# A change to a kernel

A Trainium2 kernel in raw Bass. Each change is traced through the code before it is run; then its result is given, and at the end why.

## The inputs

The reference program's inputs, by name, type and shape:

~~~text
x: float32 [2, 256, 512]
ctx_4096: float32 [2, 512, 512]
L0_attn_Wq: float32 [512, 512]
L0_attn_Wk: float32 [512, 128]
L0_attn_Wv: float32 [512, 128]
L0_attn_Wo: float32 [512, 512]
L0_xattn_Wq: float32 [512, 512]
L0_xattn_bq: float32 [512]
L0_xattn_Wk: float32 [512, 512]
L0_xattn_bk: float32 [512]
L0_ffn_w_gate: float32 [1376, 512]
L0_ffn_w_up: float32 [1376, 512]
L0_ffn_w_down: float32 [512, 1376]
~~~

## The kernel

This version passes the check below. Parts that the changes do not touch are left out, as marked.

~~~python
from contextlib import ExitStack
import numpy as np
import concourse.bass as bass
from concourse import mybir
F32 = mybir.dt.float32
F32R = mybir.dt.float32r
F16 = mybir.dt.float16
BF16 = mybir.dt.bfloat16
ALU = mybir.AluOpType
ACT = mybir.ActivationFunctionType
AX = mybir.AxisListType
P = 128
B, T, D = 2, 256, 512
TT = B * T // P
KD = D // P
HEADS, KV, DH = 32, 8, 16
GROUP = HEADS // KV
NG = B * KV
CTX = 512
PT = CTX // P
INNER = 1376
IT = 11
LAST = INNER - (IT - 1) * P
QK = (HEADS + KV) * DH
QKV = QK + KV * DH
SLOT = 4 * DH
MASKED = -1.0e30
EPS = 1e-5
ROUND = 1.5 * 2.0 ** 23
INTER_SCALE = 1.0 / 16
def inner_rows(it):
    return P if it < IT - 1 else LAST
def decoder_layer(nc, x_d, ctx_d, ctxT_d, wqkv_d, wo_d, xwq_d, xwk_d, bq_d, bk_d,
                  gate_d, up_d, down_d, ident_d, mask_d, rope_d, out_d):
    stack = ExitStack()
    with stack:
        def sb(name, shape, dt=F32, where=stack):
            return where.enter_context(nc.sbuf_tensor(name, shape, dt))
        def sem(name):
            return stack.enter_context(nc.semaphore(name))
        x = sb("x", [P, TT, D])
        xn = sb("xn", [P, 2, D])
        xnT = sb("xnT", [P, KD, B * T])
        wqkv = sb("wqkv", [P, KD, QKV])
        wo = sb("wo", [P, KD, D])
        xwq = sb("xwq", [P, KD, D])
        xwk = sb("xwk", [P, KD, D])
        amat = sb("amat", [P, KD, D])
        raw = sb("raw", [P, IT * D])
        gate_q = sb("gate_q", [P, KD, INNER], BF16)
        up_q = sb("up_q", [P, KD, INNER], BF16)
# ... lines 52 to 63 left out
        cvec = sb("cvec", [P, KD + 1])
        vaug = sb("vaug", [P, TT, KV, 2 * DH])
        stat = sb("stat", [P, 2, 6])
        mv = sb("mv", [P, 2, 2])
# ... lines 68 to 75 left out
        rden = sb("rden", [P, 2, 2, GROUP])
        part = sb("part", [P, 3, 5])
        tot = sb("tot", [P, 3])
        scl = sb("scl", [P, 3])
        inv = sb("inv", [P, 3])
        out_scale = sb("out_scale", [P, 2])
        xr = sb("xr", [P, TT])
        xmx = sb("xmx", [P, TT])
        xnb = sb("xnb", [P, TT])
        xsum = sb("xsum", [P, TT])
        xrs = sb("xrs", [P, TT])
        ctx_tok0 = sb("ctx_tok0", [P, 2, D])
        ctx_tok = [ctx_tok0[:, :, :], xwq[:, 0:2, :]]
        ctx_cols = xwk
        down_q = wqkv[:, :, :].rearrange("p a b -> p (a b)").bitcast(BF16)[:, 0:IT * D]
        early = ExitStack()
        stk = sb("stk", [P, 2, HEADS + KV, 4, DH], F32, early)
# ... lines 93 to 96 left out
        late = ExitStack()
        ctxT, ctx_n = [None] * B, [None] * B
        ctxT[0] = sb("ctxT0", [P, KD, CTX], F32, late)
        ctx_n[0] = sb("ctx_n0", [P, PT, D], F32, late)
        sb("unused", [P, 2 * (HEADS + KV) * 4 * DH - 2 * KD * CTX], F32, late)
        gT = sb("gT", [P, KD, B * T], F32, late)
        xprob = sb("xprob", [P, 2, CTX], F32, late)
        xprobT = sb("xprobT", [P, 2, PT, P], F32, late)
        ctxT[1] = sb("ctxT1", [P, KD, CTX], F32, late)
        ctx_n[1] = sb("ctx_n1", [P, PT, D], F32, late)
        h_hi = sb("h_hi", [P, KD, B * T], F16, late)
        h_lo = sb("h_lo", [P, KD, B * T], F16, late)
        gate_s = sb("gate_s", [P, 2, T], F32, late)
        inter = sb("inter", [P, 2, T], F32, late)
        in_hi = sb("in_hi", [P, 3, T], F16, late)
        in_lo = sb("in_lo", [P, 3, T], F16, late)
        late.close()
        sb("shared_places", [P, 72 * 256])
        ps = stack.enter_context(nc.psum_tensor("ps", [P, 8, D], F32))
        x_in = [sem(f"x_in{t}") for t in range(TT)]
        ident_in = sem("ident_in")
        const_in, wqkv_in, xw_in, wo_in, raw_in = (
            sem("const_in"), sem("wqkv_in"), sem("xw_in"), sem("wo_in"), sem("raw_in"))
        ctxT_in, ctx_in = [sem(f"ctxT_in{b}") for b in range(B)], [sem(f"ctx_in{b}") for b in range(B)]
        m_placed = [sem("m_placed0"), sem("m_placed1")]
        out_stored = sem("out_stored")
        consts_set, bkbc_set, stack_set = sem("consts_set"), sem("bkbc_set"), sem("stack_set")
        dot_ready = sem("dot_ready")
        var_ready, rstd_ready, xn_ready = sem("var_ready"), sem("rstd_ready"), sem("xn_ready")
        xnT_ps, xnT_sb = sem("xnT_ps"), sem("xnT_sb")
        qkv_ps, rope_read, roped_ready, v_sb = (
            sem("qkv_ps"), sem("rope_read"), sem("roped_ready"), sem("v_sb"))
        hi_ready, lo_ready = sem("hi_ready"), sem("lo_ready")
        stT_ps, stT_act, stT_dve = sem("stT_ps"), sem("stT_act"), sem("stT_dve")
        side_full = [sem("side_full0"), sem("side_full1")]
        side_read = [sem("side_read0"), sem("side_read1")]
        u_ps, u_sb = sem("u_ps"), sem("u_sb")
        smax_ps, max_done, mT_ps, m_sb = sem("smax_ps"), sem("max_done"), sem("mT_ps"), sem("m_sb")
        sT_ps, exp_done, causal_done = sem("sT_ps"), sem("exp_done"), sem("causal_done")
        pv_ps, pv_sb, oT_ps, norm_done = sem("pv_ps"), sem("pv_sb"), sem("oT_ps"), sem("norm_done")
        abs_done, inv_ready, whole_ready, tern_ready = (
            sem("abs_done"), sem("inv_ready"), sem("whole_ready"), sem("tern_ready"))
        tot_ready, dve_step = sem("tot_ready"), sem("dve_step")
        xnb_ready, hT_hi = sem("xnb_ready"), sem("hT_hi")
        gate_ps, up_ps, gate_sb, inter_ready, in_hi_ready, in_lo_ready = (
            sem("gate_ps"), sem("up_ps"), sem("gate_sb"), sem("inter_ready"),
            sem("in_hi_ready"), sem("in_lo_ready"))
        down_ps, out_ready = sem("down_ps"), sem("out_ready")
        def bank(n, width=D):
            return ps[:, n, 0:width]
        def qkv_bank(t):
            return ps[:, 1 + 2 * (t % 2):3 + 2 * (t % 2), :].rearrange("p a b -> p (a b)")
        NST = 5
        def st_bank(s):
            return 5 + s % 3
        def st_evacuated(eng, s):
            if s >= 2 * NST:
                wait_side_read(eng, "st", s)
                return
            if s % 2 == 0:
                eng.wait_ge(stT_act, s // 2 + 1)
            else:
                eng.wait_ge(stT_dve, s // 2 + 1)
        def st_target(s):
            t, n = divmod(s, NST)
            if n < KV // 2:
                return qsT[t // 2][:, 4 * n:4 * n + 4, (t % 2) * P:(t % 2 + 1) * P]
            return ksT[:, 0:4, t * P:(t + 1) * P]
        def group(i):
            b, g = divmod(i, KV)
            return b, g, g // 2, 64 * (g % 2)
        def chunks(w):
            if w < 2:
                return [(P, k * INNER, INNER) for k in range(KD)]
            quarter = (IT - 1) * D // 4
            return [(P, k * quarter, quarter) for k in range(4)] + [(LAST, (IT - 1) * D, D)]
        def tern_target(w):
            return [gate_q[:, :, :].rearrange("p a b -> p (a b)"),
                    up_q[:, :, :].rearrange("p a b -> p (a b)"), down_q][w]
        CH = [0, 4, 8, 13]
        def norm_no(layer, t):
            return t if layer == 0 else TT + 4 * (t // 2) + 2 * (layer - 1) + t % 2
        BESIDE = {
            0: ([("pq", 2)], [("pk", 2)]),
            1: ([("lo", 2, 0), ("lo", 2, 1), ("st", 10)], [("pq", 3)]),
            2: ([("st", 11), ("part", 0)], [("pk", 3), ("lo", 3, 0)]),
            3: ([("lo", 3, 1), ("st", 12)], [("sum", 0), ("a", 0), ("tern", 0, 0)]),
            4: ([("st", 13)], [("a", 1), ("tern", 0, 1)]),
            5: ([("st", 14)], [("st", 15), ("tern", 0, 2)]),
            6: ([("st", 16)], [("st", 17), ("tern", 0, 3)]),
            7: ([("st", 18)], [("st", 19)]),
            8: ([], [("a", 2), ("abs", 1, 0)]),
            9: ([], [("a", 3), ("abs", 1, 1)]),
            10: ([], [("c",), ("abs", 1, 2)]),
            11: ([("dot",)], [("abs", 1, 3), ("part", 1)]),
            12: ([("cc", 0)], [("sum", 1), ("cc", 1), ("tern", 1, 0)]),
            13: ([("wo", 0)], [("wo", 1), ("n2", 0), ("tern", 1, 1)]),
            14: ([("xT", 1, 0)], [("n2", 1), ("xT", 1, 1), ("tern", 1, 2), ("tern", 1, 3)]),
            15: ([("g", 0, 0)], [("g", 0, 1)]),
            16: ([("xs", 0)], [("xs", 1), ("abs", 2, 0), ("abs", 2, 1)]),
            17: ([("xpT", 0)], [("xpT", 1), ("abs", 2, 2)]),
            18: ([("xo", 0)], [("xo", 1), ("n3", 0), ("abs", 2, 3), ("abs", 2, 4), ("part", 2)]),
            19: ([("n3", 1)], [("sum", 2), ("tern", 2, 0), ("tern", 2, 1)]),
        }
        UP_LOAD, DOWN_LOAD = 7, 14
        def beside(it, half):
            return BESIDE[it][half] if it in BESIDE else []
        AFTER = [("cc", 2), ("cc", 3), ("wo", 2), ("xT", 2, 0), ("tern", 2, 2), ("n2", 2), ("wo", 3), ("xT", 2, 1),
                 ("tern", 2, 3), ("tern", 2, 4), ("n2", 3),
                 ("ffn", 0), ("xT", 1, 2), ("ffn", 1), ("xT", 1, 3), ("ffn", 2), ("g", 1, 0), ("g", 1, 1),
                 ("ffn", 3), ("xs", 2), ("ffn", 4), ("xs", 3), ("xpT", 2), ("ffn", 5),
                 ("xo", 2), ("xpT", 3), ("n3", 2), ("ffn", 6), ("xo", 3), ("n3", 3), ("ffn", 7), ("ffn", 8),
                 ("xT", 2, 2), ("ffn", 9), ("xT", 2, 3), ("ffn", 10)] + [("ffn", n) for n in range(IT, 2 * IT + 1)]
        in_bank = ("pq", "pk", "st", "a", "c", "dot", "sum", "cc", "wo", "xT", "g", "xs", "xpT", "xo")
        side_at, used = {}, [0, 0]
        for it in range(NG + 4):
            for piece in beside(it, 0) + beside(it, 1):
                if piece[0] in in_bank:
                    side_at[piece] = (0, used[0])
                    used[0] += 1
        turn = 1
        for piece in AFTER:
            if piece[0] in in_bank:
                side_at[piece] = (turn, used[turn])
                used[turn] += 1
                turn = 1 - turn
        def side_bank(*piece):
            return ps[:, 6 + side_at[piece][0], :]
        def wait_side(eng, *piece):
            s, n = side_at[piece]
            eng.wait_ge(side_full[s], n + 1)
        def wait_side_read(eng, *piece):
            s, n = side_at[piece]
            eng.wait_ge(side_read[s], n + 1)
        def side_done(*piece):
            return side_read[side_at[piece][0]]
        block = stack.enter_context(nc.Block())
        @block.sync
        def _(sp):
            def load_x(t):
                b, q = divmod(t, 2)
                sp.dma_start(x[:, t, :], x_d[b, q * P:(q + 1) * P, :]).then_inc(x_in[t], 16)
            load_x(0)
            sp.dma_start(ident[:, :], ident_d).then_inc(ident_in, 16)
            for k in range(KD):
                sp.dma_start(wqkv[:, k, :], wqkv_d[k * P:(k + 1) * P, :]).then_inc(wqkv_in, 16)
            for t in range(1, TT):
                load_x(t)
            raw_k = raw[:, 0:KD * INNER].rearrange("p (k n) -> p k n", k=KD)
            sp.dma_start(raw_k, gate_d.rearrange("(k p) n -> p k n", p=P)).then_inc(raw_in, 16)
            sp.dma_start(xwq[:, :, :], xwq_d.rearrange("(k p) n -> p k n", p=P)).then_inc(xw_in, 16)
            sp.dma_start(xwk[:, :, :], xwk_d.rearrange("(k p) n -> p k n", p=P)).then_inc(xw_in, 16)
            sp.dma_start(wo[:, :, :], wo_d.rearrange("(k p) n -> p k n", p=P)).then_inc(wo_in, 16)
            def load_context(b):
                sp.dma_start(ctxT[b][:, :, :], ctxT_d[b].rearrange("(k p) n -> p k n", p=P)
                             ).then_inc(ctxT_in[b], 16)
                sp.dma_start(ctx_n[b][:, :, :], ctx_d[b].rearrange("(k p) n -> p k n", p=P)
                             ).then_inc(ctx_in[b], 16)
            def place_maxima(i):
                b, g, gp, base = group(i)
                sp.wait_ge(m_sb, i + 1)
                sp.wait_ge(smax_ps, i + 1)
                for q in range(2):
                    sp.dma_start(qsT[b][base:base + 1, 4 * gp:4 * gp + 4, q * P:(q + 1) * P].bitcast(F32),
                                 mT[GROUP * q:GROUP * q + GROUP, i % 2, :].bitcast(F32)
                                 ).then_inc(m_placed[i % 2], 16)
            for i in range(NG):
                place_maxima(i)
                if i == UP_LOAD:
                    for n in range(2 * NST, TT * NST):
                        wait_side(sp, "st", n)
                    load_context(0)
                    sp.wait_ge(tern_ready, CH[1])
                    sp.dma_start(raw_k, up_d.rearrange("(k p) n -> p k n", p=P)).then_inc(raw_in, 16)
                if i == DOWN_LOAD:
                    sp.wait_ge(tern_ready, CH[2])
                    sp.dma_start(raw[:, 0:(IT - 1) * D].rearrange("p (k n) -> p k n", k=IT - 1),
                                 down_d[0:(IT - 1) * P, :].rearrange("(k p) n -> p k n", p=P)
                                 ).then_inc(raw_in, 16)
                    sp.dma_start(raw[0:LAST, (IT - 1) * D:IT * D], down_d[(IT - 1) * P:INNER, :]
                                 ).then_inc(raw_in, 16)
            sp.wait_ge(sT_ps, NG)
            load_context(1)
            for t in range(TT):
                b, q = divmod(t, 2)
                sp.wait_ge(out_ready, t + 1)
                sp.dma_start(out_d[b, q * P:(q + 1) * P, :], x[:, t, :]).then_inc(out_stored, 16)
            sp.wait_ge(out_stored, 16 * TT)
        @block.gpsimd
        def _(pool):
            nc.gpsimd.memset(neghalf[:, :], -0.5).then_inc(consts_set, 1)
            nc.gpsimd.memset(ones[:, :], 1.0).then_inc(consts_set, 1)
            nc.gpsimd.memset(neground[:, :], -ROUND).then_inc(consts_set, 1)
            nc.gpsimd.memset(vaug[:, :, :, DH:2 * DH], 1.0).then_inc(consts_set, 1)
            pool.wait_ge(consts_set, 4)
            def root(n):
                pool.wait_ge(var_ready, n + 1)
                nc.gpsimd.tensor_tensor(rstd[:, n % 2:n % 2 + 1], veps[:, n % 2:n % 2 + 1],
                                        neghalf[:, :], ALU.pow).then_inc(rstd_ready, 1)
# ... lines 296 to 299 left out
            for s in range(2):
                nc.gpsimd.memset(stk[:, s, HEADS:HEADS + KV, 0, 0:1], -1.0).then_inc(stack_set, 1)
            for n in range(1, TT):
                root(n)
            pool.wait_ge(const_in, 16 * 4)
            pool.wait_ge(ident_in, 16)
            nc.gpsimd.tensor_copy(identb[:, :], ident[:, :]).then_inc(bkbc_set, 1)
# ... lines 307 to 311 left out
            def side(pieces):
                for piece in pieces:
                    if piece[0] in ("wo", "xo"):
                        root(norm_no(1 if piece[0] == "wo" else 2, piece[1]))
            for it in range(NG + 4):
                i = it - 2
# ... lines 318 to 326 left out
                side(beside(it, 0) + beside(it, 1))
            side(AFTER)
        @block.scalar
        def _(act):
            act.dma_start(rope[:, :, :, :], rope_d).then_inc(const_in, 16)
            act.dma_start(maskf[:, :], mask_d).then_inc(const_in, 16)
            act.dma_start(bqk[:, 0, :], bq_d).then_inc(const_in, 16)
            act.dma_start(bqk[:, 1, :], bk_d).then_inc(const_in, 16)
            def tile_T(t):
                act.wait_ge(xnT_ps, t + 1)
                nc.scalar.copy(xnT[:, :, t * P:(t + 1) * P],
                               bank(0).rearrange("p (k q) -> p k q", k=KD)).then_inc(xnT_sb, 1)
# ... lines 339 to 354 left out
            def stacks(t):
                for s in range(NST * t, NST * t + NST):
                    if s % 2 == 0:
                        act.wait_ge(stT_ps, s + 1)
                        nc.scalar.copy(st_target(s), bank(st_bank(s)).rearrange("p (a q) -> p a q", a=4)
                                       ).then_inc(stT_act, 1)
            def sum_abs(w, c):
                rows, at, n = chunks(w)[c]
                if c == 0:
                    act.wait_ge(raw_in, [16, 32, 64][w])
                    if w == 2:
                        act.wait_ge(v_sb, TT)
                nc.scalar.activation(tern_target(w)[0:rows, at:at + n], raw[0:rows, at:at + n], ACT.Abs,
                                     accum_out=part[0:rows, w, c:c + 1]).then_inc(abs_done, 1)
            def ternary(w, c):
                rows, at, n = chunks(w)[c]
                act.wait_ge(whole_ready, CH[w] + c + 1)
                act.wait_ge(abs_done, CH[w + 1])
                nc.scalar.activation(tern_target(w)[0:rows, at:at + n], raw[0:rows, at:at + n], ACT.Sign,
                                     bias=neground[0:rows, :]).then_inc(tern_ready, 1)
            def xattn_prob(t):
                act.wait_ge(xnb_ready, t + 1)
                if t >= 2:
                    wait_side(act, "xpT", t - 2)
                nc.scalar.activation(xprob[:, t % 2, :], side_bank("xs", t), ACT.Exp, bias=xnb[:, t:t + 1],
                                     scale=D ** -0.5, accum_out=xsum[:, t:t + 1]).then_inc(side_done("xs", t), 1)
            def ffn_gate(n):
                it = n % IT
                r = inner_rows(it)
                act.wait_ge(gate_ps, n + 1)
                if n >= 2:
                    act.wait_ge(inter_ready, n - 1)
                nc.scalar.mul(gate_s[0:r, n % 2, :], ps[0:r, 0 + n % 2, 0:T], INTER_SCALE).then_inc(gate_sb, 1)
            def ffn_high(n):
                r = inner_rows(n % IT)
                act.wait_ge(inter_ready, n + 1)
                if n >= 3:
                    act.wait_ge(down_ps, n - 2)
                nc.scalar.copy(in_hi[0:r, n % 3, :], inter[0:r, n % 2, :]).then_inc(in_hi_ready, 1)
            def side(pieces):
                for piece in pieces:
# ... lines 396 to 434 left out
                    elif kind == "xpT":
                        t = arg[0]
                        if t >= 2:
                            wait_side(act, "xo", t - 2)
                        nc.scalar.copy(xprobT[:, t % 2, :, :], side_bank(*piece).rearrange("p (k q) -> p k q", k=PT)
                                       ).then_inc(side_done(*piece), 1)
# ... lines 441 to 479 left out
        def _(dve):
            steps = [0]
            def link(ins):
                steps[0] += 1
                ins.then_inc(dve_step, 1)
                dve.wait_ge(dve_step, steps[0])
            def tile_of(n):
                return n if n < TT else 2 * ((n - TT) // 4) + n % 2
            def stats(n):
                s = n % 2
                link(nc.vector.bn_stats(stat[:, s, :], x[:, tile_of(n), :]))
                link(nc.vector.bn_aggr(mv[:, s, :], stat[:, s, :]))
                if n >= 2:
                    dve.wait_ge(rstd_ready, n - 1)
                nc.vector.tensor_scalar(veps[:, s:s + 1], mv[:, s, 1:2], EPS, None, ALU.add).then_inc(var_ready, 1)
            def normalise(n, transposed):
                s = n % 2
                dve.wait_ge(rstd_ready, n + 1)
                transposed()
                nc.vector.tensor_scalar(xn[:, s, :], x[:, tile_of(n), :], mv[:, s, 0:1], rstd[:, s:s + 1],
                                        ALU.subtract, ALU.mult).then_inc(xn_ready, 1)
# ... lines 501 to 530 left out
            def heads_low(t, e):
                dve.wait_ge(hi_ready, 2 * t + e + 1)
                r = roped[:, t % 2, :].rearrange("p (h d) -> p h d", d=DH)
                s = stk[:, t % 2, :, :, :]
                w = s.bitcast(F32R)
                if e == 0:
                    nc.vector.tensor_tensor(w[:, 0:HEADS, 3, :], r[:, 0:HEADS, :], s[:, 0:HEADS, 1, :],
                                            ALU.subtract).then_inc(lo_ready, 1)
                else:
                    nc.vector.tensor_tensor(w[:, HEADS:, 2, :], r[:, HEADS:, :], s[:, HEADS:, 1, :],
                                            ALU.subtract).then_inc(lo_ready, 1)
            def stacks(t):
                for s in range(NST * t, NST * t + NST):
                    if s % 2 == 1:
                        dve.wait_ge(stT_ps, s + 1)
                        nc.vector.tensor_copy(st_target(s), bank(st_bank(s)).rearrange("p (a q) -> p a q", a=4)
                                              ).then_inc(stT_dve, 1)
            link(nc.vector.memset(part[:, :, :], 0.0))
            for t in range(TT):
                dve.wait_ge(x_in[t], 16)
                stats(t)
                normalise(t, lambda: t >= 2 and dve.wait_ge(xnT_ps, t - 1))
            dve.wait_ge(const_in, 16 * 4)
            for t in range(2):
                rotate(t, 0)
# ... lines 556 to 563 left out
            def scale_of(w):
                wait_side(dve, "sum", w)
                nc.vector.tensor_scalar(scl[:, w:w + 1], side_bank("sum", w)[:, 0:1], 1.0 / (D * INNER), None,
                                        ALU.mult).then_inc(side_done("sum", w), 1)
                wait_side_read(dve, "sum", w)
                link(nc.vector.tensor_scalar(tot[:, w:w + 1], scl[:, w:w + 1], EPS, None, ALU.add))
                nc.vector.reciprocal(inv[:, w:w + 1], tot[:, w:w + 1]).then_inc(inv_ready, 1)
            def sum_parts(w):
                dve.wait_ge(abs_done, CH[w + 1])
                nc.vector.tensor_reduce(tot[:, w:w + 1], part[:, w, :], AX.X, ALU.add).then_inc(tot_ready, 1)
            def whole(w, c):
                dve.wait_ge(inv_ready, w + 1)
                rows, at, n = chunks(w)[c]
                v = raw[0:rows, at:at + n]
                nc.vector.tensor_scalar(v, v, inv[0:rows, w:w + 1], ROUND, ALU.mult, ALU.add
                                        ).then_inc(whole_ready, 1)
            def add_self(t):
                wait_side(dve, "wo", t)
                nc.vector.tensor_tensor(x[:, t, :], x[:, t, :], side_bank("wo", t), ALU.add
                                        ).then_inc(side_done("wo", t), 1)
                wait_side_read(dve, "wo", t)
                stats(norm_no(1, t))
            def before(layer, t):
                n = norm_no(layer, t) - 2
                if n >= TT:
                    wait_side(dve, "xT", 1 + (n - TT) % 4 // 2, tile_of(n))
                else:
                    dve.wait_ge(xnT_ps, n + 1)
            def cross_input(t):
                normalise(norm_no(1, t), lambda: before(1, t))
                dve.wait_ge(u_sb, 1)
                wait_side_read(dve, "dot")
                dve.wait_ge(xn_ready, norm_no(1, t) + 1)
                link(nc.vector.tensor_tensor_reduce(rope_tmp[:, 0:D], xn[:, norm_no(1, t) % 2, :], ubc[:, :], 1.0,
                                                    0.0, ALU.mult, ALU.add, xr[:, t:t + 1]))
                link(nc.vector.tensor_tensor(xr[:, t:t + 1], xr[:, t:t + 1], cvec[:, KD:KD + 1], ALU.add))
            def x_bias(t):
                c = slice(t, t + 1)
                wait_side(dve, "xs", t)
                link(nc.vector.tensor_reduce(xmx[:, c], side_bank("xs", t), AX.X, ALU.max))
                link(nc.vector.tensor_tensor(xmx[:, c], xmx[:, c], xr[:, c], ALU.add))
                link(nc.vector.tensor_tensor(xnb[:, c], xr[:, c], xmx[:, c], ALU.subtract))
                nc.vector.tensor_scalar(xnb[:, c], xnb[:, c], D ** -0.5, None, ALU.mult).then_inc(xnb_ready, 1)
            def add_cross(t):
                wait_side_read(dve, "xs", t)
                link(nc.vector.reciprocal(xrs[:, t:t + 1], xsum[:, t:t + 1]))
                wait_side(dve, "xo", t)
                nc.vector.scalar_tensor_tensor(out=x[:, t, :], in0=side_bank("xo", t), scalar=xrs[:, t:t + 1],
                                               in1=x[:, t, :], op0=ALU.mult, op1=ALU.add
                                               ).then_inc(side_done("xo", t), 1)
                wait_side_read(dve, "xo", t)
                stats(norm_no(2, t))
            def h_low(t):
                dve.wait_ge(hT_hi, t + 1)
                nc.vector.tensor_tensor(h_lo[:, :, t * P:(t + 1) * P],
                                        side_bank("xT", 2, t).rearrange("p (k q) -> p k q", k=KD),
                                        h_hi[:, :, t * P:(t + 1) * P], ALU.subtract
                                        ).then_inc(side_done("xT", 2, t), 1)
            def ffn(n):
                if n < B * IT:
                    r = inner_rows(n % IT)
                    dve.wait_ge(gate_sb, n + 1)
                    dve.wait_ge(up_ps, n + 1)
# ... lines 627 to 632 left out
                    nc.vector.tensor_tensor(in_lo[0:r, n % 3, :], inter[0:r, n % 2, :], in_hi[0:r, n % 3, :],
                                            ALU.subtract).then_inc(in_lo_ready, 1)
                if n and n % IT == 0:
                    b = n // IT - 1
                    dve.wait_ge(down_ps, n)
                    for q in range(2):
# ... lines 639 to 642 left out
            def side(pieces):
                for piece in pieces:
                    kind, arg = piece[0], piece[1:]
                    if kind == "pq":
                        rotate(arg[0], 0)
                    elif kind == "pk":
                        rotate(arg[0], 1)
                    elif kind == "lo":
                        heads_low(*arg)
                    elif kind == "st" and arg[0] % 2 == 1:
                        wait_side(dve, *piece)
                        nc.vector.tensor_copy(st_target(arg[0]), side_bank(*piece).rearrange("p (a q) -> p a q", a=4)
                                              ).then_inc(side_done(*piece), 1)
                    elif kind == "c":
                        wait_side(dve, *piece)
                        row = rope_tmp[:, 0:D].rearrange("p (k q) -> p k q", k=KD)
                        nc.vector.tensor_tensor(row, side_bank(*piece).rearrange("p (k q) -> p k q", k=KD),
                                                ident[:, :].unsqueeze(1).broadcast_to([P, KD, P]),
                                                ALU.mult).then_inc(side_done(*piece), 1)
                        wait_side_read(dve, *piece)
                        link(nc.vector.tensor_reduce(cvec[:, 0:KD], row, AX.X, ALU.add))
                    elif kind == "dot":
                        wait_side(dve, *piece)
                        nc.vector.tensor_copy(cvec[:, KD:KD + 1], side_bank(*piece)[:, 0:1]
                                              ).then_inc(side_done(*piece), 1)
                    elif kind == "part":
                        sum_parts(*arg)
                    elif kind == "sum":
                        scale_of(*arg)
                        if arg[0] == 2:
                            link(nc.vector.tensor_tensor(out_scale[:, 0:1], scl[:, 0:1], scl[:, 1:2], ALU.mult))
                            link(nc.vector.tensor_scalar(out_scale[:, 1:2], out_scale[:, 0:1], scl[:, 2:3],
                                                         1.0 / INTER_SCALE, ALU.mult, ALU.mult))
                    elif kind == "tern":
                        whole(*arg)
                    elif kind == "wo":
                        add_self(*arg)
                    elif kind == "n2":
                        cross_input(*arg)
                    elif kind == "xs":
                        x_bias(*arg)
                    elif kind == "xo":
                        add_cross(*arg)
                    elif kind == "n3":
                        normalise(norm_no(2, arg[0]), lambda: before(2, arg[0]))
                    elif kind == "xT" and arg[0] == 2:
                        h_low(arg[1])
                    elif kind == "ffn":
                        ffn(*arg)
            dve.wait_ge(consts_set, 4)
            for it in range(NG + 4):
                i = it - 1
                if 0 <= i < NG:
                    dve.wait_ge(mT_ps, i + 1)
                    if i >= 2:
# ... lines 698 to 718 left out
                                            AX.X, ALU.max).then_inc(max_done, 1)
                    nc.vector.tensor_reduce(mx[:, i % 2, 1, :],
                                            ps[:, 1:3, :].rearrange("p a (h k) -> p (a h) k", h=2),
                                            AX.X, ALU.max).then_inc(max_done, 1)
                side(beside(it, 1))
            side(AFTER)
        @block.tensor
        def _(pe):
            def transpose_tile(to, src):
                for k in range(KD):
                    mm = nc.tensor.transpose(to[:, k * P:(k + 1) * P], src[:, k * P:(k + 1) * P], ident[:, :])
                return mm
            def tile_T(t):
                pe.wait_ge(xn_ready, t + 1)
                if t >= 1:
                    pe.wait_ge(xnT_sb, t)
                transpose_tile(bank(0), xn[:, t % 2, :]).then_inc(xnT_ps, 1)
            def project(out, t, e):
                lo, hi = ((0, D), (D, QKV))[e]
                for k in range(KD):
                    if t == 0:
                        pe.wait_ge(wqkv_in, 16 * (k + 1))
                    mm = nc.tensor.matmul(out, xnT[:, k, t * P:(t + 1) * P], wqkv[:, k, lo:hi],
                                          start=(k == 0), stop=(k == KD - 1))
                return mm
            def stack_T(to, s):
                t = s // NST
                for a in range(4):
                    h = 8 * (s - NST * t) + 2 * a
                    mm = nc.tensor.transpose(to[:, a * P:(a + 1) * P],
                                             stk[:, t % 2, h:h + 2, :, :].rearrange("p h c d -> p (h c d)"),
                                             ident[:, :])
                return mm
            def stacks(t):
                for s in range(NST * t, NST * t + NST):
                    pe.wait_ge(lo_ready, 2 * t + 1 + (s % NST) // (NST - 1))
                    if s >= 3:
                        st_evacuated(pe, s - 3)
                    stack_T(bank(st_bank(s)), s).then_inc(stT_ps, 1)
            def side_products(pieces):
                for piece in pieces:
                    kind, arg = piece[0], piece[1:]
                    if piece in side_at:
                        s, n = side_at[piece]
                        to = ps[:, 6 + s, :]
                        if n >= 1:
                            pe.wait_ge(side_read[s], n)
                    if kind == "pq":
                        pe.wait_ge(xnT_sb, arg[0] + 1)
                        mm = project(to, arg[0], 0)
                    elif kind == "pk":
                        mm = project(to[:, 0:QKV - D], arg[0], 1)
                    elif kind == "st":
                        n = arg[0]
                        pe.wait_ge(lo_ready, 2 * (n // NST) + 1 + (n % NST) // (NST - 1))
                        mm = stack_T(to, n)
                    elif kind == "a":
                        m = arg[0]
                        if m == 0:
                            pe.wait_ge(xw_in, 32)
                        for k in range(KD):
                            mm = nc.tensor.matmul(to, xwq[:, k, m * P:(m + 1) * P], xwk[:, k, :],
                                                  start=(k == 0), stop=(k == KD - 1))
                    elif kind == "c":
                        for k in range(KD):
                            mm = nc.tensor.matmul(to, bqbc[:, k, :], xwk[:, k, :],
                                                  start=(k == 0), stop=(k == KD - 1))
                    elif kind == "dot":
                        pe.wait_ge(dot_ready, 1)
                        mm = nc.tensor.matmul(to[:, 0:1], ones[:, :], dotp[:, :], start=True, stop=True)
                    elif kind == "sum":
                        w = arg[0]
                        pe.wait_ge(tot_ready, w + 1)
                        mm = nc.tensor.matmul(to[:, 0:1], ones[:, :], tot[:, w:w + 1], start=True, stop=True)
                    elif kind == "cc":
                        t = arg[0]
                        pe.wait_ge(norm_done, 2 * KV * (t // 2 + 1))
                        mm = transpose_tile(to, ctx_tok[t // 2][:, t % 2, :])
                    elif kind == "wo":
                        t = arg[0]
                        wait_side_read(pe, "cc", t)
                        pe.wait_ge(wo_in, 16)
                        for k in range(KD):
                            mm = nc.tensor.matmul(to, ctx_cols[:, k, t * P:(t + 1) * P], wo[:, k, :],
                                                  start=(k == 0), stop=(k == KD - 1))
                    elif kind == "xT":
                        n = norm_no(*arg)
                        pe.wait_ge(xn_ready, n + 1)
                        mm = transpose_tile(to, xn[:, n % 2, :])
                    elif kind == "g":
                        b, half = arg
                        wait_side_read(pe, "xT", 1, 2 * b)
                        wait_side_read(pe, "xT", 1, 2 * b + 1)
                        wait_side_read(pe, "a", KD - 1)
                        wait_side_read(pe, "dot")
                        for j in range(2):
                            m = 2 * half + j
                            for k in range(KD):
                                mm = nc.tensor.matmul(to[:, j * T:(j + 1) * T], amat[:, k, m * P:(m + 1) * P],
                                                      xnT[:, k, b * T:(b + 1) * T],
                                                      start=(k == 0), stop=(k == KD - 1))
                    elif kind == "xs":
                        t = arg[0]
                        b = t // 2
# ... lines 823 to 825 left out
                        for m in range(KD):
                            mm = nc.tensor.matmul(to, gT[:, m, t * P:(t + 1) * P], ctxT[b][:, m, :],
                                                  start=(m == 0), stop=(m == KD - 1))
                    elif kind == "xpT":
                        t = arg[0]
                        wait_side_read(pe, "xs", t)
                        mm = transpose_tile(to, xprob[:, t % 2, :])
                    elif kind == "xo":
                        t = arg[0]
                        wait_side_read(pe, "xpT", t)
                        pe.wait_ge(ctx_in[t // 2], 16)
                        for k in range(PT):
                            mm = nc.tensor.matmul(to, xprobT[:, t % 2, k, :], ctx_n[t // 2][:, k, :],
                                                  start=(k == 0), stop=(k == PT - 1))
                    elif kind == "ffn":
                        n = arg[0]
                        if n < B * IT:
                            ffn_up(n)
                        if n >= 1:
# ... lines 845 to 847 left out
            def ffn_up(n):
                b, it = divmod(n, IT)
                r = inner_rows(it)
                cols = slice(it * P, it * P + r)
                if it == 0:
                    for t in (2 * b, 2 * b + 1):
                        wait_side_read(pe, "xT", 2, t)
                if n == 0:
                    pe.wait_ge(tern_ready, CH[2])
# ... lines 857 to 864 left out
                            mm = nc.tensor.matmul(ps[0:r, where + n % 2, 0:T], w[:, k, cols],
                                                  h[:, k, b * T:(b + 1) * T],
                                                  start=(k == 0 and h is h_hi), stop=(k == KD - 1 and h is h_lo))
                    mm.then_inc(ready, 1)
            def ffn_down(n):
                b, it = divmod(n, IT)
                r = inner_rows(it)
                pe.wait_ge(in_lo_ready, n + 1)
                if n == 0:
                    pe.wait_ge(tern_ready, CH[3])
                if n == IT:
                    pe.wait_ge(out_ready, 2)
                for q in range(2):
                    for half in (in_hi, in_lo):
                        mm = nc.tensor.matmul(bank(4 + q), half[0:r, n % 3, q * P:(q + 1) * P],
                                              down_q[0:r, it * D:(it + 1) * D],
                                              start=(it == 0 and half is in_hi),
                                              stop=(it == IT - 1 and half is in_lo))
                mm.then_inc(down_ps, 1)
            pe.wait_ge(ident_in, 16)
            tile_T(0)
            tile_T(1)
            for t in range(2):
                pe.wait_ge(xnT_sb, t + 1)
                project(qkv_bank(t)[:, 0:D], t, 0).then_inc(qkv_ps, 1)
                project(qkv_bank(t)[:, D:QKV], t, 1).then_inc(qkv_ps, 1)
            tile_T(2)
            tile_T(3)
            pe.wait_ge(bkbc_set, 4)
            pe.wait_ge(xw_in, 32)
            pe.wait_ge(xnT_sb, TT)
            for k in range(KD):
                mm = nc.tensor.matmul(bank(0), bkbc[:, k, :], xwq[:, k, :], start=(k == 0), stop=(k == KD - 1))
            mm.then_inc(u_ps, 1)
            stacks(0)
            stacks(1)
            def scores_by_query(i):
                b, g, gp, base = group(i)
                rows = slice(base, base + 64)
                if i == 0:
                    pe.wait_ge(u_sb, 1)
                    pe.wait_ge(rope_read, 4)
                    pe.wait_ge(v_sb, 2)
                if i == KV:
                    pe.wait_ge(v_sb, TT)
                    for s in range(2 * NST, 4 * NST):
                        st_evacuated(pe, s)
                if i >= 1:
# ... lines 913 to 932 left out
            def maxima_T(i):
                pe.wait_ge(max_done, 2 * (i + 1))
                nc.tensor.transpose(ps[0:2 * GROUP, 2, 0:P], mx[:, i % 2, :, :].rearrange("p q h -> p (q h)"),
                                    ident[:, :]).then_inc(mT_ps, 1)
# ... lines 937 to 964 left out
            def output_T(i):
                pe.wait_ge(pv_sb, i + 1)
                for q in range(2):
                    mm = nc.tensor.transpose(ps[:, 7, T + q * P:T + (q + 1) * P], oT[:, i % 2, q * P:(q + 1) * P],
                                             ident[:, :])
                mm.then_inc(oT_ps, 1)
# ... lines 971 to 986 left out
            pe.wait_ge(norm_done, 2 * NG)
            side_products(AFTER)
def kernel(**inputs):
    import concourse.bacc as _bacc
# ... lines 991 to 1000 left out
    arrays = {
        "x": a["x"], "ctx": a["ctx_4096"],
        "ctxT": a["ctx_4096"].transpose(0, 2, 1),
        "wqkv": np.concatenate([wq, a["L0_attn_Wk"], a["L0_attn_Wv"]], 1),
        "wo": a["L0_attn_Wo"], "xwq": a["L0_xattn_Wq"], "xwk": a["L0_xattn_Wk"],
        "bq": a["L0_xattn_bq"].reshape(KD, P).T, "bk": a["L0_xattn_bk"].reshape(KD, P).T,
        "gate": a["L0_ffn_w_gate"].T, "up": a["L0_ffn_w_up"].T, "down": a["L0_ffn_w_down"].T,
# ... lines 1008 to 1011 left out
    args = [nc.dram_tensor(k, v.shape, F32, kind="ExternalInput").ap() for k, v in arrays.items()]
    out = nc.dram_tensor("out_dram", (B, T, D), F32, kind="ExternalOutput").ap()
# ... lines 1014 to 1017 left out
~~~

## The check

Each version is built for the chip and then run in the instruction-level simulator with its race detector on. The run must end, and the outputs must be finite and agree with the reference within bounds. A version can fail by a data race, a semaphore race, a deadlock, NaN or inf, wrong values, a read of memory that it has not written, or a refusal by the build. The simulator fills memory that was never written with NaN and refuses most reads of bytes that still belong to an earlier tile.

## Change 1, to the kernel above

~~~diff
--- before.py
+++ after.py
@@ -177,36 +177,35 @@
         def norm_no(layer, t):
             return t if layer == 0 else TT + 4 * (t // 2) + 2 * (layer - 1) + t % 2
         BESIDE = {
-            0: ([("pq", 2)], [("pk", 2)]),
-            1: ([("lo", 2, 0), ("lo", 2, 1), ("st", 10)], [("pq", 3)]),
-            2: ([("st", 11), ("part", 0)], [("pk", 3), ("lo", 3, 0)]),
-            3: ([("lo", 3, 1), ("st", 12)], [("sum", 0), ("a", 0), ("tern", 0, 0)]),
-            4: ([("st", 13)], [("a", 1), ("tern", 0, 1)]),
-            5: ([("st", 14)], [("st", 15), ("tern", 0, 2)]),
-            6: ([("st", 16)], [("st", 17), ("tern", 0, 3)]),
-            7: ([("st", 18)], [("st", 19)]),
-            8: ([], [("a", 2), ("abs", 1, 0)]),
-            9: ([], [("a", 3), ("abs", 1, 1)]),
-            10: ([], [("c",), ("abs", 1, 2)]),
-            11: ([("dot",)], [("abs", 1, 3), ("part", 1)]),
-            12: ([("cc", 0)], [("sum", 1), ("cc", 1), ("tern", 1, 0)]),
-            13: ([("wo", 0)], [("wo", 1), ("n2", 0), ("tern", 1, 1)]),
-            14: ([("xT", 1, 0)], [("n2", 1), ("xT", 1, 1), ("tern", 1, 2), ("tern", 1, 3)]),
-            15: ([("g", 0, 0)], [("g", 0, 1)]),
-            16: ([("xs", 0)], [("xs", 1), ("abs", 2, 0), ("abs", 2, 1)]),
-            17: ([("xpT", 0)], [("xpT", 1), ("abs", 2, 2)]),
-            18: ([("xo", 0)], [("xo", 1), ("n3", 0), ("abs", 2, 3), ("abs", 2, 4), ("part", 2)]),
-            19: ([("n3", 1)], [("sum", 2), ("tern", 2, 0), ("tern", 2, 1)]),
+            0: ([("part", 0), ("sum", 0), ("pq", 2)], [("a", 0), ("whole", 0, 0)]),
+            1: ([("pk", 2), ("lo", 2, 0), ("tern", 0, 0)], [("pq", 3), ("lo", 2, 1), ("whole", 0, 1)]),
+            2: ([("st", 10), ("tern", 0, 1)], [("pk", 3), ("lo", 3, 0), ("whole", 0, 2), ("whole", 0, 3)]),
+            3: ([("lo", 3, 1), ("st", 11), ("tern", 0, 2), ("tern", 0, 3)], [("a", 1)]),
+            4: ([("st", 12)], [("st", 13)]),
+            5: ([("st", 14)], [("a", 2)]),
+            6: ([("st", 15)], [("st", 16), ("abs", 1, 0)]),
+            7: ([("st", 17)], [("st", 18), ("abs", 1, 1)]),
+            8: ([("st", 19)], [("a", 3), ("abs", 1, 2)]),
+            9: ([], [("c",), ("abs", 1, 3), ("part", 1)]),
+            10: ([("dot",)], [("sum", 1), ("whole", 1, 0)]),
+            11: ([("tern", 1, 0)], [("cc", 0), ("whole", 1, 1), ("whole", 1, 2)]),
+            12: ([("cc", 1), ("tern", 1, 1), ("tern", 1, 2)], [("wo", 0), ("whole", 1, 3)]),
+            13: ([("wo", 1), ("tern", 1, 3)], [("n2", 0), ("xT", 1, 0)]),
+            14: ([("n2", 1), ("xT", 1, 1)], [("g", 0, 0)]),
+            15: ([("g", 0, 1)], [("xs", 0)]),
+            16: ([("xs", 1)], [("xpT", 0), ("abs", 2, 0), ("abs", 2, 1)]),
+            17: ([("xpT", 1)], [("xo", 0), ("abs", 2, 2), ("abs", 2, 3)]),
+            18: ([("xo", 1), ("n3", 0), ("abs", 2, 4), ("part", 2)], [("n3", 1), ("xT", 2, 0), ("sum", 2)]),
+            19: ([("whole", 2, 0), ("whole", 2, 1), ("xT", 2, 1)], [("cc", 2), ("whole", 2, 2), ("tern", 2, 0), ("tern", 2, 1)]),
         }
-        UP_LOAD, DOWN_LOAD = 7, 14
+        UP_LOAD, CTX_LOAD, DOWN_LOAD = 3, 8, 12
+        AFTER = [("cc", 3), ("whole", 2, 3), ("whole", 2, 4), ("wo", 2), ("tern", 2, 2), ("tern", 2, 3), ("tern", 2, 4),
+                 ("ffn", 0), ("wo", 3), ("n2", 2), ("ffn", 1), ("xT", 1, 2), ("n2", 3), ("ffn", 2), ("xT", 1, 3),
+                 ("g", 1, 0), ("g", 1, 1), ("ffn", 3), ("xs", 2), ("xs", 3), ("ffn", 4), ("xpT", 2), ("ffn", 5),
+                 ("xo", 2), ("xpT", 3), ("ffn", 6), ("n3", 2), ("xo", 3), ("ffn", 7), ("n3", 3), ("xT", 2, 2), ("ffn", 8),
+                 ("xT", 2, 3)] + [("ffn", n) for n in range(9, 2 * IT + 1)]
         def beside(it, half):
             return BESIDE[it][half] if it in BESIDE else []
-        AFTER = [("cc", 2), ("cc", 3), ("wo", 2), ("xT", 2, 0), ("tern", 2, 2), ("n2", 2), ("wo", 3), ("xT", 2, 1),
-                 ("tern", 2, 3), ("tern", 2, 4), ("n2", 3),
-                 ("ffn", 0), ("xT", 1, 2), ("ffn", 1), ("xT", 1, 3), ("ffn", 2), ("g", 1, 0), ("g", 1, 1),
-                 ("ffn", 3), ("xs", 2), ("ffn", 4), ("xs", 3), ("xpT", 2), ("ffn", 5),
-                 ("xo", 2), ("xpT", 3), ("n3", 2), ("ffn", 6), ("xo", 3), ("n3", 3), ("ffn", 7), ("ffn", 8),
-                 ("xT", 2, 2), ("ffn", 9), ("xT", 2, 3), ("ffn", 10)] + [("ffn", n) for n in range(IT, 2 * IT + 1)]
         in_bank = ("pq", "pk", "st", "a", "c", "dot", "sum", "cc", "wo", "xT", "g", "xs", "xpT", "xo")
         side_at, used = {}, [0, 0]
         for it in range(NG + 4):
@@ -240,8 +239,9 @@
             sp.dma_start(ident[:, :], ident_d).then_inc(ident_in, 16)
             for k in range(KD):
                 sp.dma_start(wqkv[:, k, :], wqkv_d[k * P:(k + 1) * P, :]).then_inc(wqkv_in, 16)
-            for t in range(1, TT):
-                load_x(t)
+                if k < 2:
+                    load_x(1 + k)
+            load_x(3)
             raw_k = raw[:, 0:KD * INNER].rearrange("p (k n) -> p k n", k=KD)
             sp.dma_start(raw_k, gate_d.rearrange("(k p) n -> p k n", p=P)).then_inc(raw_in, 16)
             sp.dma_start(xwq[:, :, :], xwq_d.rearrange("(k p) n -> p k n", p=P)).then_inc(xw_in, 16)
@@ -262,10 +262,11 @@
                                  ).then_inc(m_placed[i % 2], 16)
             for i in range(NG):
                 place_maxima(i)
-                if i == UP_LOAD:
+                if i == CTX_LOAD:
                     for n in range(2 * NST, TT * NST):
                         wait_side(sp, "st", n)
                     load_context(0)
+                if i == UP_LOAD:
                     sp.wait_ge(tern_ready, CH[1])
                     sp.dma_start(raw_k, up_d.rearrange("(k p) n -> p k n", p=P)).then_inc(raw_in, 16)
                 if i == DOWN_LOAD:
@@ -673,7 +674,7 @@
                             link(nc.vector.tensor_tensor(out_scale[:, 0:1], scl[:, 0:1], scl[:, 1:2], ALU.mult))
                             link(nc.vector.tensor_scalar(out_scale[:, 1:2], out_scale[:, 0:1], scl[:, 2:3],
                                                          1.0 / INTER_SCALE, ALU.mult, ALU.mult))
-                    elif kind == "tern":
+                    elif kind == "whole":
                         whole(*arg)
                     elif kind == "wo":
                         add_self(*arg)
@@ -883,11 +884,12 @@
                 mm.then_inc(down_ps, 1)
             pe.wait_ge(ident_in, 16)
             tile_T(0)
-            tile_T(1)
             for t in range(2):
                 pe.wait_ge(xnT_sb, t + 1)
                 project(qkv_bank(t)[:, 0:D], t, 0).then_inc(qkv_ps, 1)
                 project(qkv_bank(t)[:, D:QKV], t, 1).then_inc(qkv_ps, 1)
+                if t == 0:
+                    tile_T(1)
             tile_T(2)
             tile_T(3)
             pe.wait_ge(bkbc_set, 4)
~~~

### Trace

1. Hunks in order.
   - `BESIDE`, `AFTER`: reordered; this renumbers `side_at` (banks 6, 7; `side_full`, `side_read`). The new kind "whole" names the DVE half of the old "tern". `xT 2 0`, `xT 2 1` and `cc 2` move into the loop.
   - `UP_LOAD` 7 to 3, `DOWN_LOAD` 14 to 12, new `CTX_LOAD` 8: touch `raw`, `ctxT[0]`, `ctx_n[0]`, `raw_in`.
   - SP start: x loads 1 and 2 go between `wqkv` loads.
   - `place_maxima` loop: context load split from the up load.
   - DVE `side`: `kind == "whole"` calls `whole`.
   - PE start: `tile_T(1)` moves after `project` of tile 0; banks 0 to 4, `xnT_ps`.

2. Numbering. Bank 6 runs sum0=0, pq2=1, a0=2, pk2=3, pq3=4, st10=5, pk3=6, st11=7, a1=8, st12..14=9..11, a2=12, st15..19=13..17, a3=18, c=19, dot=20, sum1=21, cc0=22, cc1=23, wo0=24, wo1=25, xT10=26, xT11=27, g=28,29, xs=30,31, xpT=32,33, xo=34,35, xT20=36, sum2=37, xT21=38, cc2=39. AFTER starts with cc3 on bank 7 and wo2 on bank 6 as 40. Every piece with n>=1 waits `side_read[s] >= n` on PE, so increments from ACT and DVE cannot overtake one another.

3. Is the first bank-6 write, now sum0, clear of prologue `st` 7 (5+7%3=6)? PE waits `tot_ready >= 1`. DVE issues `sum_parts(0)` after its prologue copy of s=7, and the Trainium skill's PSUM page calls the VectorE queue strict FIFO. That wait holds PE behind the copy.

4. Does part 0 at trip 0 starve? It needs `abs_done >= 4`. No ("abs",0,c) piece exists, so those calls are in unprinted ACT lines; their place is not shown. Printed needs are only `raw_in` 16. sum0 then needs `tot_ready`, and DVE needs `side_full`: no cycle in printed lines.

5. whole/tern counts. `whole_ready` order: (0,0) trip 0; (0,1) trip 1; (0,2),(0,3) trip 2; (1,0) trip 10; (1,1),(1,2) trip 11; (1,3) trip 12; (2,0..2) trip 19; (2,3),(2,4) AFTER. Thus 1..13 in order. tern(0,0) trip 1 waits 1; (1,3) trip 13 waits 8; (2,4) waits 13. Each follows its whole. `inv_ready` 1, 2, 3 come from trips 0, 10, 18. The renamed kind leaves no `whole` uncalled.

6. Raw reuse. At i=3 SP waits `tern_ready >= 4`; tern(0,3) is at trip 3 half 0, and ternary is the last reader of the gate data. At i=12 it waits 8; tern(1,3) is at trip 13 half 0, fed by whole(1,3) in trip 12. SP reaches that wait only after `m_sb >= 13`, which belongs to trip 13. Later maxima wait behind it, but (1,3) needs none of them. `abs` 2 waits `raw_in` 64 at trip 16. It also waits `v_sb >= TT` before writing `down_q` over `wqkv`; pk3 precedes that.

7. Rotation order. pq3 now precedes lo(2,1). `roped[:, t % 2]` keeps tiles 2 and 3 apart, and `lo_ready` still counts (2,0),(2,1),(3,0),(3,1). st10 waits 5, st14 waits 6, st15 waits 7, st19 waits 8, all earlier pieces. The inner waits of `rotate` and `heads_high` are left out.

8. Can st19 in trip 8 half 0 meet `if i == KV: ... st_evacuated(pe, s)`? For s=19 this waits `side_read[0] >= 18`. If PE ran `scores_by_query(8)` before half 0 of trip 8, it would wait on a transpose it has not yet issued. The PE loop body is in lines 971 to 986, unseen. DVE's loop starts with `mT_ps` for it-1 and ends with the maxima then `side(beside(it, 1))`, so half 0 has its place before the maxima on DVE. `maxima_T` writes bank 2, which scores rewrite, so a filler between the two is natural on PE. This favours half 0 first but does not prove it.

9. Context load. CTX_LOAD at i=8 waits `side_full` of every st 10..19, and PE's last `stk` read is st19 at trip 8. The load over `stk` follows the readers; xs0 needs it at trip 15.

10. Aliases of weights. a3 (trip 8) and c (trip 9) precede cc0 (trip 11) on PE, and ACT copies cc only after its `side_full`, so `xwk` is free. PE issues a3 before the outputs of groups 8 and up, so overwriting `xwq[:, 0:2]` through `ctx_tok[1]` comes after the a reads.

11. Norm chain. Stats order: wo0=4, wo1=5, xo0=6, xo1=7, wo2=8, wo3=9, xo2=10, xo3=11. Pool's `root` follows the same pieces in that order. Normalise order: n2 0, n2 1, n3 0, n3 1, n2 2, n2 3, n3 2, n3 3 = 4..11. stats(8) comes after normalise(6), stats(9) after normalise(7). `before(1,2)`: n=6, giving ("xT",2,0), trip 18; `before(1,3)` gives ("xT",2,1), trip 19; `before(2,2)` gives ("xT",1,2). All precede.

12. Does moved `xT 2 0` overwrite a live buffer? `h_hi` and `h_lo` lie in the late region over early tensors whose lines 93 to 96 are unseen. If score inputs lie there, the last reader on PE is scores by key of group 15: Pool's `i = it - 2` suggests trip 17. ACT writes `h_hi` only after PE's trip-18 transpose, and the Trainium skill's TensorE page says matmuls complete in program order. An aliased reader on another engine cannot be checked.

13. cc2 at trip 19 waits `norm_done >= 32`. The loop has NG+4=20 trips, so group 15 ends by trip 19; cc0 at trip 11 needs 16, the same distance. Whether the outputs stand before half 1 on PE is in the unseen loop.

14. AFTER. cc3 on bank 7 follows `norm_done >= 2 * NG`. ffn0 needs xT(2,0), xT(2,1) and `tern_ready` 8, all earlier; ffn1's down product waits 13, and tern(2,4) is before ffn0. xo2 on bank 7 follows xs3's reader, listed before it. xT(2,2) waits `xn_ready` 11 after n3 2. The last trips, ffn 21 and 22, follow all side pieces.

15. Start. PE does `tile_T(0)`, project tile 0 into banks 1,2, then `tile_T(1)` with `xn_ready` 2 and `xnT_sb` 1 into bank 0. DVE's normalise(3) waits `xnT_ps` 2, which needs only `wqkv_in`. No circular wait. x loads keep separate `x_in` semaphores and all four are issued.

16. Weighing. Every printed count closes. The riskiest access is `h_hi` written at trip 18, held by `pe` order and `side_full` of xT(2,0). What remains open is st19 against `scores_by_query(8)`, and cc2 against the last outputs; either would hang the run if the unseen loop had the other order. A pass is forecast, deadlock being the leading alternative.

Verdict before the run: it passes the check (chance of passing: 69 in 100).

### Result

The version failed with a semaphore race.

~~~text
SemaphoreRace: PE (I-1374) waits for semaphore $106 wqkv_in >= 16, which can be met by SP (I-54) (incremented it to 16) and also by SP (I-59) (incremented it to 64): on hardware the wait may pass after either.
~~~

## Trying a fix

PE's wait in `project` for k=0 asks `wqkv_in >= 16`. SP I-54 brings the count to 16, and SP I-59, the last `wqkv` load, brings it to 64. Four loads share one counter, and their parts on different DMA engines finish independently, so 16 may be made of increments from later loads while k=0 is unfinished. Before the change `tile_T(1)` stood first: it needs `x_in[1]`, whose load followed all four `wqkv` loads, so their increments lay before the wait. Moving `tile_T(1)` behind the first projection set the race off, and load 1 now also precedes k=1. A repair that keeps the start by chunk has to tell the chunks apart. One semaphore per chunk does that; waiting for 64 would also be sound, but gives up the start by chunk. The other printed input waits count every issued load.

~~~diff
--- before.py
+++ after.py
@@ -117,5 +117,5 @@
         ident_in = sem("ident_in")
         const_in, wqkv_in, xw_in, wo_in, raw_in = (
-            sem("const_in"), sem("wqkv_in"), sem("xw_in"), sem("wo_in"), sem("raw_in"))
+            sem("const_in"), [sem(f"wqkv_in{k}") for k in range(KD)], sem("xw_in"), sem("wo_in"), sem("raw_in"))
         ctxT_in, ctx_in = [sem(f"ctxT_in{b}") for b in range(B)], [sem(f"ctx_in{b}") for b in range(B)]
         m_placed = [sem("m_placed0"), sem("m_placed1")]
@@ -239,5 +239,5 @@
             sp.dma_start(ident[:, :], ident_d).then_inc(ident_in, 16)
             for k in range(KD):
-                sp.dma_start(wqkv[:, k, :], wqkv_d[k * P:(k + 1) * P, :]).then_inc(wqkv_in, 16)
+                sp.dma_start(wqkv[:, k, :], wqkv_d[k * P:(k + 1) * P, :]).then_inc(wqkv_in[k], 16)
                 if k < 2:
                     load_x(1 + k)
@@ -739,5 +739,5 @@
                 for k in range(KD):
                     if t == 0:
-                        pe.wait_ge(wqkv_in, 16 * (k + 1))
+                        pe.wait_ge(wqkv_in[k], 16)
                     mm = nc.tensor.matmul(out, xnT[:, k, t * P:(t + 1) * P], wqkv[:, k, lo:hi],
                                           start=(k == 0), stop=(k == KD - 1))
~~~

Each `wqkv_in[k]` receives one load's 16 and nothing else, so each wait can be met only by its own chunk; both projections of tile 0 reuse it safely. Three semaphores are added, and the printed allocations stay below the 256 on the core, of which some are reserved. A left-out line that uses `wqkv_in` as one semaphore would break the build, which is unlikely. The larger risk is a second fault in the reordered pieces, such as st19 against `scores_by_query(8)` or the early `part` 0. A pass is still favoured. Chance of passing: 77 in 100.

The patched version passed the check.

The pass confirms that one counter per `wqkv` chunk removes the race, and that no second fault lay behind it for this check; the patched version was not run on a chip. It cures the fault and adds no order beyond each chunk's own completion. The interleaved x loads, the start by chunk and the moved `tile_T(1)` all stay; three more semaphores are the price. No left-out use of `wqkv_in` broke the build.

## Why change 1 failed

By the Trainium skill's DMA page an engine's increment lands only after that engine's earlier writes. Each load spans 128 partitions and so all 16 engines, which is how a full `x_in[1]` vouched for the loads issued before it. That the checker credited this chain is likely, not run. A chip could be harmed (not run): a later load's early completions can fill the count while chunk 0's data is missing.

The trace in hindsight. Step 15 missed the fault. Of the `xnT_ps` 2 that normalise(3) waits for it says "needs only `wqkv_in`. No circular wait. x loads keep separate `x_in` semaphores". The "only" is false, since `tile_T(1)` also needs `x_in[1]` through `xn_ready` 2. The step tested the moved `tile_T(1)` for deadlock and for the sharing of the x semaphores, and took the `wqkv_in` counts as sound. Step 1 described loads 1 and 2 as going between the `wqkv` loads, yet listed only banks and `xnT_ps` for the PE hunk. Step 16's "Every printed count closes" is therefore false.

The printed code sufficed: the waits `16 * (k + 1)` on a shared counter, and `tile_T(1)` as the only earlier PE wait that reached a load issued after all four.

The hangs that steps 8, 13 and 16 left open, st19 against `scores_by_query(8)` and cc2 against the last outputs, did not occur in the patched version, whose patch leaves those lines alone.

To carry over. When a change moves a wait or reorders DMAs around a semaphore shared by several loads, check each wait on a partial count. Every increment that the wait does not count must be ordered after the wait or after the increments that it counts, or, as here before the change, the loads that it counts must be known complete before the wait. Without such cover, wait for the total of all the loads, hold the later loads back until the wait has passed, or give each load its own semaphore, waited to the full 16.
